# A change to a kernel

A Trainium2 kernel in raw Bass. Each change is traced through the code before it is run; then its result is given, and at the end why.

## The inputs

From the reference program:

~~~python
kernel_name = 'mk_dlrm_tower_d1_rec_r8_8b0d45'
~~~

The reference program's inputs, by name, type and shape:

~~~text
dense_ctx: float32 [2048, 16]
ids: int32 [2048, 39]
tbl_0: float32 [12500, 64]
tbl_1: float32 [125000, 64]
tbl_2: float32 [1000, 64]
tbl_3: float32 [1250, 64]
tbl_4: float32 [125000, 64]
tbl_5: float32 [1000, 64]
tbl_6: float32 [125000, 64]
tbl_7: float32 [1000, 64]
tbl_8: float32 [1000, 64]
tbl_9: float32 [1250, 64]
tbl_10: float32 [1250, 64]
tbl_11: float32 [12500, 64]
tbl_12: float32 [1000, 64]
tbl_13: float32 [12500, 64]
tbl_14: float32 [1000, 64]
tbl_15: float32 [1250, 64]
tbl_16: float32 [1250, 64]
tbl_17: float32 [1250, 64]
tbl_18: float32 [1250, 64]
tbl_19: float32 [1000, 64]
tbl_20: float32 [1000, 64]
tbl_21: float32 [12500, 64]
tbl_22: float32 [1000, 64]
tbl_23: float32 [1000, 64]
tbl_24: float32 [1250, 64]
tbl_25: float32 [12500, 64]
tbl_26: float32 [12500, 64]
tbl_27: float32 [1250, 64]
tbl_28: float32 [1000, 64]
tbl_29: float32 [1000, 64]
tbl_30: float32 [1000, 64]
tbl_31: float32 [12500, 64]
tbl_32: float32 [1000, 64]
tbl_33: float32 [1250, 64]
tbl_34: float32 [1250, 64]
tbl_35: float32 [1000, 64]
tbl_36: float32 [1250, 64]
tbl_37: float32 [1000, 64]
tbl_38: float32 [1000, 64]
W_top1: float32 [272, 512]
b_top1: float32 [512]
W_top2: float32 [512, 256]
b_top2: float32 [256]
W_top3: float32 [256, 1]
L0_rec_p_weight: float32 [4096, 256]
~~~

## The kernel

This version passes the check below. Lines that stand in the diff are not repeated here, as marked.

~~~python
import concourse.bass as bass
from concourse import mybir
from contextlib import ExitStack
BATCH = 2048
EMB = 64
OUTER = 256
HID1 = 512
HID2 = 256
DENSE = 16
P = 128
TILES = BATCH // P
CHUNK_TILES = 4
CHUNKS = TILES // CHUNK_TILES
# ... lines 14 to 45 stand in the diff
    ACT = mybir.ActivationFunctionType
    AX = mybir.AxisListType
    FIELDS = len(tables)
# ... lines 49 to 55 stand in the diff
        def ps(name, shape):
            return ctx.enter_context(nc.psum_tensor(name, shape, fp32))
        def sem(name):
# ... lines 59 to 75 stand in the diff
        z_sb = late[:, 0:2 * CB].rearrange("p (m b) -> p m b", m=2)
        h1_sb = late[:, 2 * CB:6 * CB].rearrange("p (m b) -> p m b", m=4)
        h2_sb = late[:, 6 * CB:8 * CB].rearrange("p (m b) -> p m b", m=2)
        w1_sb = sb("w1_sb", [P, OUTER // P, HID1], fp32)
        w1d_sb = sb("w1d_sb", [DENSE, HID1], fp32)
        w2_sb = sb("w2_sb", [P, HID1 // P, HID2], fp32)
        w3_sb = sb("w3_sb", [P, HID2 // P], fp32)
        b1_sb = sb("b1_sb", [P, HID1 // P], fp32)
        b2_sb = sb("b2_sb", [P, HID2 // P], fp32)
        dense_sb = sb("dense_sb", [P, TILES, DENSE], fp32)
        dense_t = sb("dense_t", [DENSE, TILES * P], fp32)
        hot_sum = sb("hot_sum", [P, CHUNK_TILES, EMB], fp32)
# ... lines 88 to 119 stand in the diff
        pair_w_ready = sem("pair_w_ready")
        hot_summed = sem("hot_summed")
        slot_free = sem("slot_free")
        s_ready = sem("s_ready")
        rep_done = sem("rep_done")
        rep_copied = sem("rep_copied")
        rot_done = sem("rot_done")
        prod_ready = sem("prod_ready")
        prod_used = sem("prod_used")
        z_copied = sem("z_copied")
        h1_done = sem("h1_done")
        h1_ready = sem("h1_ready")
        h2_done = sem("h2_done")
# ... lines 133 to 179 stand in the diff
            sp.wait_ge(out_landed, 16)
        @block.gpsimd
        def _(pool):
            with pool.Fori(0, CHUNKS // 2) as pair:
                for u in range(2 * CHUNK_TILES):
                    pool.wait_ge(index_landed[u], (pair + 1) * 16)
                    pool.wait_ge(slot_free, pair * (2 * CHUNK_TILES) + u + 1)
                    pool.sem_inc(tiles_begun, 1)
                    for g, f in enumerate(cold):
                        nc.gpsimd.indirect_dma_start(
                            out=gathered[:, u, g, :], out_offset=None, in_=tables[f],
                            in_offset=bass.IndirectOffsetOnAxis(ap=index[:, u, f:f + 1], axis=0),
# ... lines 192 to 197 stand in the diff
            with nc.allow_non_contiguous_dma(reason="a few hundred single elements"):
# ... lines 199 to 396 stand in the diff
                    for m in range(2):
                        last = nc.tensor.matmul(z_ps[:, m, :], wa[0:rows, k, m * P:(m + 1) * P],
                                                prod[0:rows, k % PRODS, :], start=k == 0, stop=k == PAIR_TILES - 1)
# ... lines 400 to 426 stand in the diff
def kernel(**inputs):
    import numpy as np
    import concourse.bacc as bacc
    from concourse.bass_utils import run_bass_kernel_spmd
    arrays = {f"in_{name}": np.ascontiguousarray(inputs[name]) for name in _INS}
    arrays["in_eye"] = np.eye(P, dtype=np.float32)
    lane = np.arange(P)[:, None]
    arrays["in_row_of"] = np.concatenate(
        [lane * j + np.arange(j)[None, :] for j in (SMALL_J, MID_J)], axis=1).astype(np.float32)
    nc = bacc.Bacc("TRN2", target_bir_lowering=False, num_devices=1)
    ap = {name: nc.dram_tensor(name, a.shape, mybir.dt.from_np(a.dtype), kind="ExternalInput").ap()
          for name, a in arrays.items()}
    y = nc.dram_tensor("y", (BATCH, 1), mybir.dt.float32, kind="ExternalOutput").ap()
    tower(nc, ap["in_dense_ctx"], ap["in_ids"], [ap[f"in_{t}"] for t in _TABLES], ap["in_W_top1"], ap["in_b_top1"],
          ap["in_W_top2"], ap["in_b_top2"], ap["in_W_top3"], ap["in_L0_rec_p_weight"], ap["in_eye"], ap["in_row_of"], y)
    return run_bass_kernel_spmd(nc, [arrays], core_ids=[0]).results[0]["y"]
~~~

## The check

Each version is built for the chip and then run in the instruction-level simulator with its race detector on. The run must end, and the outputs must be finite and agree with the reference within bounds. A version can fail by a data race, a semaphore race, a deadlock, NaN or inf, wrong values, a read of memory that it has not written, or a refusal by the build. The simulator fills memory that was never written with NaN and refuses most reads of bytes that still belong to an earlier tile.

## Change 1, to the kernel above

~~~diff
--- before.py
+++ after.py
@@ -14,32 +14,25 @@
 CB = CHUNK_TILES * P
 ROWS_P = 125
 SMALL_J, MID_J = 8, 10
-N_SMALL, N_MID = 16, 4
+N_SMALL, N_MID = 16, 2
 N_HOT = N_SMALL + N_MID
+HALF = N_SMALL // 2
+SEGMENTS = [(0, HALF, SMALL_J), (HALF, HALF, SMALL_J), (N_SMALL, N_MID, MID_J)]
 KT_CHUNK = N_SMALL * SMALL_J + N_MID * MID_J
+BUILT = [sum(n * j for _, n, j in SEGMENTS[:g]) for g in range(len(SEGMENTS))]
 PARTS = 3
 SLOTS = MID_J
 AHEAD = SMALL_J
-STAGES = 4
 ROTS = EMB // 2
 PAIR_TILES = ROTS // 2 + 1
 TURN = ROTS // 2
+WRAP = EMB - 2 * TURN + 1
 PRODS = 3
 def split_tables(rows):
     small = [f for f, r in enumerate(rows) if r == SMALL_J * ROWS_P][:N_SMALL]
     mid = [f for f, r in enumerate(rows) if r == MID_J * ROWS_P][:N_MID]
     hot = small + mid
     return hot, [f for f in range(len(rows)) if f not in hot]
-def pair_pieces(d0):
-    cut = [0] + ([TURN] if d0 == 0 else []) + [EMB - d0 - TURN + 1]
-    out = [(a, b - a, [(0, TURN, 0)]) for a, b in zip(cut, cut[1:])]
-    for i in range(cut[-1], min(EMB, EMB - d0)):
-        n = EMB - d0 - i
-        out.append((i, 1, [(0, n, 0), (n, TURN - n, EMB)]))
-    if d0:
-        out.append((EMB - d0, d0, [(0, TURN, EMB)]))
-    return out
-PIECES = {TURN: pair_pieces(TURN), 0: pair_pieces(0)}
 def tower(nc, dense_ctx, ids, tables, w1, b1, w2, b2, w3, w_pair, eye, row_of, out):
     fp32, bf16, fp16, i32 = mybir.dt.float32, mybir.dt.bfloat16, mybir.dt.float16, mybir.dt.int32
     ALU = mybir.AluOpType
@@ -49,7 +42,8 @@
     hot, cold = split_tables([t.shape[0] for t in tables])
     COLD = len(cold)
     J = [SMALL_J] * N_SMALL + [MID_J] * N_MID
-    KT0 = [sum(J[:n]) for n in range(N_HOT)]
+    ids_rows = nc.dram_tensor("ids_rows", (CHUNKS, N_HOT, CB), fp16)
+    around = nc.dram_tensor("around", (2, EMB - WRAP, 2 * TURN, OUTER), fp32)
     with ExitStack() as ctx:
         def sb(name, shape, dt):
             return ctx.enter_context(nc.sbuf_tensor(name, shape, dt))
@@ -59,17 +53,20 @@
             return ctx.enter_context(nc.semaphore(name))
         ids_sb = sb("ids_sb", [P, TILES, FIELDS], i32)
         index = sb("index", [P, 2 * CHUNK_TILES, FIELDS], i32)
-        ids_hot = sb("ids_hot", [P, CHUNKS * N_HOT + 2, CHUNK_TILES], fp16)
+        ids_hot = sb("ids_hot", [P, TILES, N_HOT], fp16)
+        ids_bc = sb("ids_bc", [P, N_HOT * CB], fp16)
         eye_sb = sb("eye_sb", [P, P], fp32)
         eye_h = sb("eye_h", [P, P], fp16)
         row_sb = sb("row_sb", [P, SMALL_J + MID_J], fp32)
-        stage = sb("stage", [P, STAGES, MID_J * EMB], fp32)
-        rest = sb("rest", [P, 2, MID_J * EMB], fp32)
-        parts = sb("parts", [P, KT_CHUNK, PARTS, EMB], bf16)
-        parts_flat = parts[:, :, :, :].rearrange("p k s e -> p (k s e)")
+        early = sb("early", [P, 4 * MID_J * EMB], fp32)
+        stage = early[:, 0:2 * MID_J * EMB].rearrange("p (h x) -> p h x", h=2)
+        rest = early[:, 2 * MID_J * EMB:].rearrange("p (h x) -> p h x", h=2)
+        prod = early[:, 0:PRODS * CB].rearrange("p (k b) -> p k b", k=PRODS)
+        s_rep = early[:, PRODS * CB:(PRODS + 1) * CB]
+        parts = sb("parts", [P, KT_CHUNK * PARTS * EMB], bf16)
         gathered = sb("gathered", [P, 2 * CHUNK_TILES, COLD, EMB], fp32)
-        ids_bc = sb("ids_bc", [P, 2, CB], fp16)
         onehot = sb("onehot", [P, SLOTS, CB], bf16)
+        ids_t = sb("ids_t", [N_HOT, TILES * P], fp16)
         wa = sb("wa", [P, PAIR_TILES, OUTER], fp32)
         late = sb("late", [P, PAIR_TILES * OUTER], fp32)
         wb = late[:, :].rearrange("p (k o) -> p k o", k=PAIR_TILES)
@@ -88,32 +85,32 @@
         cold_sum = sb("cold_sum", [P, CHUNK_TILES, EMB], fp32)
         s_ext = sb("s_ext", [P, CHUNK_TILES, 3, EMB], fp32)
         s_row = s_ext[:, :, :, :].rearrange("p t c e -> p t (c e)")
-        s_rep = sb("s_rep", [P, CB], fp32)
-        prod = sb("prod", [P, PRODS, CB], fp32)
         y_sb = sb("y_sb", [P, TILES], fp32)
-        acc_ps = ps("acc_ps", [P, 2, 512])
-        bc_ps = ps("bc_ps", [P, 2, 512])
+        acc_ps = ps("acc_ps", [P, 4, 512])
         rot_ps = ps("rot_ps", [P, 2, 512])
         z_ps = ps("z_ps", [P, 2, 512])
         ids_landed = sem("ids_landed")
         index_landed = [sem(f"index_landed{i}") for i in range(2 * CHUNK_TILES)]
         const_landed = sem("const_landed")
-        table_landed = [sem(f"table_landed{i}") for i in range(STAGES)]
+        table_landed = [sem(f"table_landed{i}") for i in range(2)]
         weight_landed = sem("weight_landed")
+        around_landed = sem("around_landed")
         pair_w_landed = sem("pair_w_landed")
         tile_landed = [sem(f"tile_landed{i}") for i in range(2 * CHUNK_TILES)]
         tiles_begun = sem("tiles_begun")
         out_landed = sem("out_landed")
         ids_hot_ready = sem("ids_hot_ready")
         eye_h_ready = sem("eye_h_ready")
+        ids_tr = sem("ids_tr")
+        ids_t_ready = sem("ids_t_ready")
+        ids_stored = sem("ids_stored")
+        ids_bc_landed = [sem(f"ids_bc_landed{i}") for i in range(2)]
         hi_ready = sem("hi_ready")
         rest_ready = sem("rest_ready")
         mid_ready = sem("mid_ready")
         lo_ready = sem("lo_ready")
         dense_tr = sem("dense_tr")
         dense_ready = sem("dense_ready")
-        bc_done = sem("bc_done")
-        bc_copied = sem("bc_copied")
         hot_ready = sem("hot_ready")
         hot_free = sem("hot_free")
         wb_cleared = sem("wb_cleared")
@@ -133,47 +130,60 @@
         h2_ready = sem("h2_ready")
         y_done = sem("y_done")
         y_copied = sem("y_copied")
-        PAIR_LOADS = 2 * (1 + sum(len(runs) for d in PIECES for _, _, runs in PIECES[d])) - 1
         COPIES = [[CHUNK_TILES * EMB, P], [0, 3], [1, EMB]]
+        PAIR_LOADS = 2 * (2 * 3 + 1)
         block = ctx.enter_context(nc.Block())
+        def segment_pairs(eng, g):
+            first, n, j = SEGMENTS[g]
+            return eng.Fori(0, n // 2), first, j
         @block.sync
         def _(sp):
-            ids_t = ids.rearrange("(p t) f -> p t f", p=P)
-            for u in range(2):
-                sp.dma_start(index[:, u, :], ids_t[:, u, :]).then_inc(index_landed[u], 16)
-            sp.dma_start(ids_sb[:, :, :], ids.rearrange("(p t) f -> p t f", p=P)).then_inc(ids_landed, 16)
+            ids_tiles = ids.rearrange("(p t) f -> p t f", p=P)
+            sp.dma_start(index[:, 0, :], ids_tiles[:, 0, :]).then_inc(index_landed[0], 16)
+            sp.dma_start(ids_sb[:, :, :], ids_tiles).then_inc(ids_landed, 16)
             sp.dma_start(eye_sb[:, :], eye).then_inc(const_landed, 16)
             sp.dma_start(row_sb[:, :], row_of).then_inc(const_landed, 16)
+            sp.dma_start(index[:, 1, :], ids_tiles[:, 1, :]).then_inc(index_landed[1], 16)
+            def load_table(n):
+                sp.dma_start(stage[0:ROWS_P, n % 2, 0:J[n] * EMB],
+                             tables[hot[n]].rearrange("(p j) e -> p (j e)", j=J[n])).then_inc(table_landed[n % 2], 16)
+            load_table(0)
+            load_table(1)
             sp.dma_start(dense_sb[:, :, :], dense_ctx.rearrange("(p t) f -> p t f", p=P)).then_inc(const_landed, 16)
             for u in range(2, 2 * CHUNK_TILES):
-                sp.dma_start(index[:, u, :], ids_t[:, u, :]).then_inc(index_landed[u], 16)
-            for n, f in enumerate(hot):
-                if n >= STAGES:
-                    sp.wait_ge(lo_ready, n - STAGES + 1)
-                sp.dma_start(stage[0:ROWS_P, n % STAGES, 0:J[n] * EMB],
-                             tables[f].rearrange("(p j) e -> p (j e)", j=J[n])).then_inc(table_landed[n % STAGES], 16)
+                sp.dma_start(index[:, u, :], ids_tiles[:, u, :]).then_inc(index_landed[u], 16)
+            steps = [(EMB, 1), (1, EMB)]
+            for a, (step_i, step_j) in enumerate(steps):
+                for half, j in enumerate((EMB - TURN, 0)):
+                    src = bass.AP(w_pair.tensor, (WRAP * step_i + j * step_j) * OUTER,
+                                  [[step_i * OUTER, EMB - WRAP], [step_j * OUTER, TURN], [1, OUTER]])
+                    sp.dma_start(around[a, :, half * TURN:(half + 1) * TURN, :], src).then_inc(around_landed, 16)
+            for n in range(2, N_HOT):
+                sp.wait_ge(rest_ready, n - 1)
+                load_table(n)
             sp.wait_ge(wb_cleared, 1)
-            def load_pairs(at, i, n, d, k, n_k, wrap):
-                j = i + d + k - wrap
-                for dst, base, step_i, step_k in ((wa, EMB * i + j, EMB + 1, 1), (wb, EMB * j + i, EMB + 1, EMB)):
-                    src = bass.AP(w_pair.tensor, base * OUTER, [[step_i * OUTER, n], [step_k * OUTER, n_k], [1, OUTER]])
-                    if dst is wb and d == 0 and k == 0:
-                        if n_k > 1:
-                            src = bass.AP(w_pair.tensor, (base + EMB) * OUTER,
-                                          [[step_i * OUTER, n], [step_k * OUTER, n_k - 1], [1, OUTER]])
-                            sp.dma_start(dst[at:at + n, 1:n_k, :], src).then_inc(pair_w_landed, 16)
-                    else:
-                        sp.dma_start(dst[at:at + n, k:k + n_k, :], src).then_inc(pair_w_landed, 16)
-            for at0, d in ((0, TURN), (EMB, 0)):
-                for i, n, runs in PIECES[d]:
-                    at = at0 + (i - (TURN if at0 else 0)) % EMB
-                    for k, n_k, wrap in runs:
-                        load_pairs(at, i, n, d, k, n_k, wrap)
-            load_pairs(0, 0, ROTS, TURN, TURN, 1, 0)
+            for a, (dst, (step_i, step_j)) in enumerate(zip((wa, wb), steps)):
+                for at, i, n, j, k0 in (
+                    (0, 0, WRAP, TURN, 0),
+                    (EMB - TURN, EMB - TURN, TURN, 0, 0),
+                    (EMB, TURN, WRAP, TURN, a),
+                    (P - TURN, 0, TURN, 0, a),
+                ):
+                    src = bass.AP(w_pair.tensor, (i * step_i + (j + k0) * step_j) * OUTER,
+                                  [[(step_i + step_j) * OUTER, n], [step_j * OUTER, TURN - k0], [1, OUTER]])
+                    sp.dma_start(dst[at:at + n, k0:TURN, :], src).then_inc(pair_w_landed, 16)
+                src = bass.AP(w_pair.tensor, ROTS * step_j * OUTER, [[(step_i + step_j) * OUTER, ROTS], [1, OUTER]])
+                sp.dma_start(dst[0:ROTS, TURN, :], src).then_inc(pair_w_landed, 16)
+            sp.wait_ge(around_landed, 16 * 4)
+            for a, dst in enumerate((wa, wb)):
+                for at, i, j, k0 in ((WRAP, WRAP, WRAP + TURN, 0), (EMB + WRAP, WRAP + TURN, WRAP + TURN, a)):
+                    src = bass.AP(around, ((a * (EMB - WRAP) + i - WRAP) * 2 * TURN + j + k0 - (EMB - TURN)) * OUTER,
+                                  [[(2 * TURN + 1) * OUTER, TURN - 1], [OUTER, TURN - k0], [1, OUTER]])
+                    sp.dma_start(dst[at:at + TURN - 1, k0:TURN, :], src).then_inc(pair_w_landed, 16)
             with sp.Fori(1, CHUNKS // 2) as pair:
                 for u in range(2 * CHUNK_TILES):
                     sp.wait_ge(tile_landed[u], pair * (16 * COLD))
-                    sp.dma_start(index[:, u, :], ids_t[:, bass.ds(pair * (2 * CHUNK_TILES) + u, 1), :]
+                    sp.dma_start(index[:, u, :], ids_tiles[:, bass.ds(pair * (2 * CHUNK_TILES) + u, 1), :]
                                  .rearrange("p t f -> p (t f)")).then_inc(index_landed[u], 16)
             sp.wait_ge(y_copied, CHUNKS)
             sp.dma_start(out.rearrange("(p t) o -> p (t o)", p=P), y_sb[:, :]).then_inc(out_landed, 16)
@@ -192,6 +202,39 @@
                         ).then_inc(tile_landed[u], 16)
         @block.scalar
         def _(act):
+            act.wait_ge(ids_tr, 1)
+            nc.scalar.activation(ids_t[:, :], z_ps[0:N_HOT, :, :].rearrange("p m b -> p (m b)").bitcast(fp16),
+                                 ACT.Copy).then_inc(ids_t_ready, 1)
+            act.wait_ge(ids_t_ready, 1)
+            act.dma_start(ids_rows[:, :, :].rearrange("c n b -> n c b"),
+                          ids_t[:, :].rearrange("n (c b) -> n c b", b=CB)).then_inc(ids_stored, 16)
+            def load_ids(c, part):
+                first, n = ((0, HALF), (HALF, N_HOT - HALF))[part]
+                if c:
+                    act.wait_ge(hot_ready, (c - 1) * KT_CHUNK + (BUILT[1], KT_CHUNK)[part])
+                src = bass.AP(ids_rows, (c * N_HOT + first) * CB, [[0, P], [1, n * CB]])
+                act.dma_start(ids_bc[:, first * CB:(first + n) * CB], src).then_inc(ids_bc_landed[part], 16)
+            def part_of(kt, j, s):
+                return parts[0:ROWS_P, bass.ds(kt * (PARTS * EMB), j * PARTS * EMB)]\
+                    .rearrange("p (j s e) -> p j s e", s=PARTS, e=EMB)[:, :, s, :]
+            def split(g):
+                loop, first, j = segment_pairs(act, g)
+                with loop as m:
+                    for h in range(2):
+                        kt = m * (2 * j) + (BUILT[g] + h * j)
+                        act.wait_ge(table_landed[h], m * 16 + (first // 2 + 1) * 16)
+                        nc.scalar.activation(part_of(kt, j, 0), stage[0:ROWS_P, h, 0:j * EMB]
+                                             .rearrange("p (j e) -> p j e", e=EMB), ACT.Copy).then_inc(hi_ready, 1)
+                        act.wait_ge(rest_ready, m * 2 + (first + h + 1))
+                        nc.scalar.activation(part_of(kt, j, 1), rest[0:ROWS_P, h, 0:j * EMB]
+                                             .rearrange("p (j e) -> p j e", e=EMB), ACT.Copy).then_inc(mid_ready, 1)
+            act.wait_ge(ids_stored, 16)
+            load_ids(0, 0)
+            load_ids(0, 1)
+            split(0)
+            load_ids(1, 0)
+            for g in (1, 2):
+                split(g)
             act.dma_start(w1_sb[:, :, :], w1[0:OUTER, :].rearrange("(k p) m -> p k m", p=P)).then_inc(weight_landed, 16)
             act.dma_start(w1d_sb[:, :], w1[OUTER:OUTER + DENSE, :]).then_inc(weight_landed, 16)
             act.dma_start(w2_sb[:, :, :], w2.rearrange("(k p) m -> p k m", p=P)).then_inc(weight_landed, 16)
@@ -199,198 +242,212 @@
                 act.dma_start(w3_sb[:, :], w3.rearrange("(k p) o -> p (k o)", p=P)).then_inc(weight_landed, 16)
                 act.dma_start(b1_sb[:, :], b1.rearrange("(k p) -> p k", p=P)).then_inc(weight_landed, 16)
                 act.dma_start(b2_sb[:, :], b2.rearrange("(k p) -> p k", p=P)).then_inc(weight_landed, 16)
-            def high(n):
-                act.wait_ge(table_landed[n % STAGES], 16 * (n // STAGES + 1))
-                nc.scalar.activation(
-                    parts[0:ROWS_P, KT0[n]:KT0[n] + J[n], 0, :],
-                    stage[0:ROWS_P, n % STAGES, 0:J[n] * EMB].rearrange("p (j e) -> p j e", e=EMB),
-                    ACT.Copy).then_inc(hi_ready, 1)
-            def middle(n):
-                act.wait_ge(rest_ready, n + 1)
-                nc.scalar.activation(
-                    parts[0:ROWS_P, KT0[n]:KT0[n] + J[n], 1, :],
-                    rest[0:ROWS_P, n % 2, 0:J[n] * EMB].rearrange("p (j e) -> p j e", e=EMB),
-                    ACT.Copy).then_inc(mid_ready, 1)
-            high(0)
-            for n in range(N_HOT):
-                if n + 1 < N_HOT:
-                    high(n + 1)
-                middle(n)
+            load_ids(1, 1)
             for c in range(CHUNKS):
                 act.wait_ge(dense_tr, c + 1)
-                nc.scalar.activation(dense_t[:, c * CB:(c + 1) * CB], bc_ps[0:DENSE, c % 2, :], ACT.Copy)\
+                nc.scalar.activation(dense_t[:, c * CB:(c + 1) * CB], z_ps[0:DENSE, c % 2, :], ACT.Copy)\
                     .then_inc(dense_ready, 1)
-            def copy_ids(table, h, built):
-                act.wait_ge(bc_done, table + 1)
-                if built is not None:
-                    act.wait_ge(hot_ready, built)
-                nc.scalar.activation(ids_bc[:, h, :], bc_ps[:, h, :], ACT.Copy).then_inc(bc_copied, 1)
-            copy_ids(0, 0, None)
-            copy_ids(1, 1, None)
+            def hidden1(c):
+                for m in range(4):
+                    act.wait_ge(h1_done, 4 * c + m + 1)
+                    nc.scalar.activation(h1_sb[:, m, :], z_ps[:, m % 2, :], ACT.Relu, bias=b1_sb[:, m:m + 1])\
+                        .then_inc(h1_ready, 1)
+            def hidden2(c):
+                for m in range(2):
+                    act.wait_ge(h2_done, 2 * c + m + 1)
+                    nc.scalar.activation(h2_sb[:, m, :], z_ps[:, m, :], ACT.Relu, bias=b2_sb[:, m:m + 1])\
+                        .then_inc(h2_ready, 1)
+            def output(c):
+                act.wait_ge(y_done, c + 1)
+                nc.scalar.activation(y_sb[:, c * CHUNK_TILES:(c + 1) * CHUNK_TILES],
+                                     acc_ps[:, 2 * ((c + 1) % 2), 0:CHUNK_TILES], ACT.Copy).then_inc(y_copied, 1)
             act.wait_ge(weight_landed, 16 * 6)
-            with act.Fori(0, CHUNKS) as c:
-                with act.Fori(0, N_SMALL // 2) as m:
-                    for h in range(2):
-                        copy_ids(c * N_HOT + m * 2 + (h + 2), h, c * KT_CHUNK + m * (2 * SMALL_J) + (h + 1) * SMALL_J)
-                with act.Fori(0, N_MID // 2) as m:
-                    for h in range(2):
-                        copy_ids(c * N_HOT + m * 2 + (N_SMALL + h + 2), h,
-                                 c * KT_CHUNK + m * (2 * MID_J) + (N_SMALL * SMALL_J + (h + 1) * MID_J))
+            for c in range(CHUNKS):
+                if c + 2 < CHUNKS:
+                    load_ids(c + 2, 0)
+                    load_ids(c + 2, 1)
+                if c:
+                    hidden1(c - 1)
                 act.wait_ge(rep_done, c + 1)
-                act.wait_ge(prod_ready, c * PAIR_TILES)
                 nc.scalar.activation(s_rep[0:EMB, :], rot_ps[0:EMB, 1, :], ACT.Copy)
                 act.wait_ge(rot_done, c * PAIR_TILES + 1)
                 nc.scalar.activation(s_rep[EMB:P, :], rot_ps[EMB:P, 0, :], ACT.Copy).then_inc(rep_copied, 1)
-                act.wait_ge(prod_used, c * PAIR_TILES + (PAIR_TILES + PRODS))
+                if c:
+                    hidden2(c - 1)
+                    output(c - 1)
+                act.wait_ge(prod_used, (c + 1) * PAIR_TILES)
                 for m in range(2):
                     nc.scalar.activation(z_sb[:, m, :], z_ps[:, m, :], ACT.Copy).then_inc(z_copied, 1)
-                for m in range(4):
-                    act.wait_ge(h1_done, 4 * c + m + 1)
-                    src = rot_ps[:, m, :] if m < 2 else z_ps[:, m - 2, :]
-                    nc.scalar.activation(h1_sb[:, m, :], src, ACT.Relu, bias=b1_sb[:, m:m + 1]).then_inc(h1_ready, 1)
-                for m in range(2):
-                    act.wait_ge(h2_done, 2 * c + m + 1)
-                    nc.scalar.activation(h2_sb[:, m, :], rot_ps[:, m, :], ACT.Relu, bias=b2_sb[:, m:m + 1])\
-                        .then_inc(h2_ready, 1)
-                act.wait_ge(y_done, c + 1)
-                nc.scalar.activation(y_sb[:, bass.ds(c * CHUNK_TILES, CHUNK_TILES)], z_ps[:, 0, 0:CHUNK_TILES],
-                                     ACT.Copy).then_inc(y_copied, 1)
+            hidden1(CHUNKS - 1)
+            hidden2(CHUNKS - 1)
+            output(CHUNKS - 1)
         @block.vector
         def _(dve):
             dve.sem_inc(slot_free, 2 * CHUNK_TILES)
-            nc.vector.memset(ids_hot[:, CHUNKS * N_HOT:, :], 0.0)
             nc.vector.memset(wb[EMB:P, 0, :], 0.0).then_inc(wb_cleared, 1)
             dve.wait_ge(ids_landed, 16)
             for n, f in enumerate(hot):
-                last = nc.vector.tensor_copy(
-                    ids_hot[:, 0:CHUNKS * N_HOT, :].rearrange("p (c n) t -> p c n t", n=N_HOT)[:, :, n, :],
-                    ids_sb[:, :, f].rearrange("p (c t) -> p c t", t=CHUNK_TILES))
+                last = nc.vector.tensor_copy(ids_hot[:, :, n], ids_sb[:, :, f])
             last.then_inc(ids_hot_ready, 1)
             dve.wait_ge(const_landed, 16 * 3)
             nc.vector.tensor_copy(eye_h[:, :], eye_sb[:, :]).then_inc(eye_h_ready, 1)
-            for n in range(N_HOT):
-                j, st, r = J[n], stage[0:ROWS_P, n % STAGES, 0:J[n] * EMB], rest[0:ROWS_P, n % 2, 0:J[n] * EMB]
-                st = st.rearrange("p (j e) -> p j e", e=EMB)
-                r = r.rearrange("p (j e) -> p j e", e=EMB)
-                dve.wait_ge(hi_ready, n + 1)
-                nc.vector.tensor_tensor(r, st, parts[0:ROWS_P, KT0[n]:KT0[n] + j, 0, :], ALU.subtract)\
-                    .then_inc(rest_ready, 1)
-                dve.wait_ge(rest_ready, n + 1)
-                dve.wait_ge(mid_ready, n + 1)
-                nc.vector.tensor_tensor(parts[0:ROWS_P, KT0[n]:KT0[n] + j, 2, :], r,
-                                        parts[0:ROWS_P, KT0[n]:KT0[n] + j, 1, :], ALU.subtract).then_inc(lo_ready, 1)
-            def build(table, tile, h, j_count, row0):
-                dve.wait_ge(bc_copied, table + 1)
-                for j in range(j_count):
-                    dve.wait_ge(hot_free, tile + j + 1)
-                    nc.vector.tensor_scalar(onehot[0:ROWS_P, j, :], ids_bc[0:ROWS_P, h, :],
-                                            row_sb[0:ROWS_P, row0 + j:row0 + j + 1], None,
-                                            ALU.is_equal).then_inc(hot_ready, 1)
-            with dve.Fori(0, CHUNKS // 2) as pair:
-                for q in range(2):
-                    c = pair * 2 + q
-                    with dve.Fori(0, N_SMALL // 2) as m:
+            def remainders(g, m, h, j, first):
+                n, kt = m * 2 + (first + h + 1), m * (2 * j) + (BUILT[g] + h * j)
+                whole = parts[0:ROWS_P, bass.ds(kt * (PARTS * EMB), j * PARTS * EMB)]\
+                    .rearrange("p (j s e) -> p j s e", s=PARTS, e=EMB)
+                st = stage[0:ROWS_P, h, 0:j * EMB].rearrange("p (j e) -> p j e", e=EMB)
+                r = rest[0:ROWS_P, h, 0:j * EMB].rearrange("p (j e) -> p j e", e=EMB)
+                dve.wait_ge(hi_ready, n)
+                nc.vector.tensor_tensor(r, st, whole[:, :, 0, :], ALU.subtract).then_inc(rest_ready, 1)
+                dve.wait_ge(rest_ready, n)
+                dve.wait_ge(mid_ready, n)
+                nc.vector.tensor_tensor(whole[:, :, 2, :], r, whole[:, :, 1, :], ALU.subtract).then_inc(lo_ready, 1)
+            def build(c):
+                for g in range(len(SEGMENTS)):
+                    loop, first, j_count = segment_pairs(dve, g)
+                    if g < 2:
+                        dve.wait_ge(ids_bc_landed[g], 16 * (c + 1))
+                    with loop as m:
                         for h in range(2):
-                            build(c * N_HOT + m * 2 + h, c * KT_CHUNK + m * (2 * SMALL_J) + h * SMALL_J, h, SMALL_J, 0)
-                    with dve.Fori(0, N_MID // 2) as m:
-                        for h in range(2):
-                            build(c * N_HOT + N_SMALL + m * 2 + h,
-                                  c * KT_CHUNK + N_SMALL * SMALL_J + m * (2 * MID_J) + h * MID_J, h, MID_J, SMALL_J)
-                    if q == 0:
-                        with dve.If(pair < 1):
-                            dve.wait_ge(pair_w_landed, 16 * PAIR_LOADS)
-                            nc.vector.tensor_tensor(wa[:, 0:PAIR_TILES - 1, :], wa[:, 0:PAIR_TILES - 1, :],
-                                                    wb[:, 0:PAIR_TILES - 1, :], ALU.add)
-                            nc.vector.tensor_tensor(wa[0:ROTS, PAIR_TILES - 1, :], wa[0:ROTS, PAIR_TILES - 1, :],
-                                                    wb[0:ROTS, PAIR_TILES - 1, :], ALU.add).then_inc(pair_w_ready, 1)
-                    dve.wait_ge(hot_free, (c + 1) * KT_CHUNK + AHEAD)
-                    for b in range(2):
-                        last = nc.vector.tensor_reduce(
-                            hot_sum[:, 2 * b:2 * b + 2, :],
-                            acc_ps[:, b, 0:2 * PARTS * EMB].rearrange("p (t s e) -> p t e s", t=2, s=PARTS), AX.X, ALU.add)
-                    last.then_inc(hot_summed, 1)
-                    for u in range(CHUNK_TILES):
-                        slot = q * CHUNK_TILES + u
-                        dve.wait_ge(tile_landed[slot], (pair + 1) * (16 * COLD))
-                        nc.vector.tensor_reduce(cold_sum[:, u, :], gathered[:, slot, :, :].rearrange("p g e -> p e g"),
-                                                AX.X, ALU.add).then_inc(slot_free, 1)
-                        dve.wait_ge(slot_free, c * CHUNK_TILES + (2 * CHUNK_TILES + u + 1))
-                        dve.wait_ge(hot_summed, c + 1)
-                        nc.vector.tensor_tensor(s_ext[:, u, :, :], bass.AP(cold_sum, u * EMB, COPIES),
-                                                bass.AP(hot_sum, u * EMB, COPIES), ALU.add).then_inc(s_ready, 1)
-                    dve.wait_ge(rep_copied, c + 1)
-                    for k in range(PAIR_TILES):
-                        rows = P if k < PAIR_TILES - 1 else ROTS
-                        dve.wait_ge(rot_done, c * PAIR_TILES + k + 1)
-                        dve.wait_ge(prod_used, c * PAIR_TILES + k + 1)
-                        nc.vector.tensor_tensor(prod[0:rows, k % PRODS, :], rot_ps[0:rows, k % 2, :],
-                                                s_rep[0:rows, :], ALU.mult).then_inc(prod_ready, 1)
+                            if c == 0:
+                                remainders(g, m, h, j_count, first)
+                            for j in range(j_count):
+                                dve.wait_ge(hot_free, m * (2 * j_count) + (c * KT_CHUNK + BUILT[g] + h * j_count + j + 1))
+                                nc.vector.tensor_scalar(
+                                    onehot[0:ROWS_P, j, :],
+                                    ids_bc[0:ROWS_P, bass.ds(m * (2 * CB) + (first + h) * CB, CB)],
+                                    row_sb[0:ROWS_P, (j_count - SMALL_J) * SMALL_J // 2 + j:
+                                           (j_count - SMALL_J) * SMALL_J // 2 + j + 1],
+                                    None, ALU.is_equal).then_inc(hot_ready, 1)
+            def sums(c):
+                dve.wait_ge(hot_free, (c + 1) * KT_CHUNK + AHEAD)
+                for b in range(2):
+                    last = nc.vector.tensor_reduce(
+                        hot_sum[:, 2 * b:2 * b + 2, :],
+                        acc_ps[:, 2 * (c % 2) + b, 0:2 * PARTS * EMB].rearrange("p (t s e) -> p t e s", t=2, s=PARTS),
+                        AX.X, ALU.add)
+                last.then_inc(hot_summed, 1)
+                for u in range(CHUNK_TILES):
+                    slot = c % 2 * CHUNK_TILES + u
+                    dve.wait_ge(tile_landed[slot], (c // 2 + 1) * 16 * COLD)
+                    nc.vector.tensor_reduce(cold_sum[:, u, :], gathered[:, slot, :, :].rearrange("p g e -> p e g"),
+                                            AX.X, ALU.add).then_inc(slot_free, 1)
+                    dve.wait_ge(slot_free, c * CHUNK_TILES + 2 * CHUNK_TILES + u + 1)
+                    dve.wait_ge(hot_summed, c + 1)
+                    nc.vector.tensor_tensor(s_ext[:, u, :, :], bass.AP(cold_sum, u * EMB, COPIES),
+                                            bass.AP(hot_sum, u * EMB, COPIES), ALU.add).then_inc(s_ready, 1)
+            def products(c):
+                dve.wait_ge(rep_copied, c + 1)
+                for k in range(PAIR_TILES):
+                    rows = P if k < PAIR_TILES - 1 else ROTS
+                    dve.wait_ge(rot_done, c * PAIR_TILES + k + 1)
+                    if c * PAIR_TILES + k >= PRODS:
+                        dve.wait_ge(prod_used, c * PAIR_TILES + k + 1 - PRODS)
+                    nc.vector.tensor_tensor(prod[0:rows, k % PRODS, :], rot_ps[0:rows, k % 2, :],
+                                            s_rep[0:rows, :], ALU.mult).then_inc(prod_ready, 1)
+            build(0)
+            for c in range(CHUNKS):
+                if c + 1 < CHUNKS:
+                    build(c + 1)
+                if c == 0:
+                    dve.wait_ge(pair_w_landed, 16 * PAIR_LOADS)
+                    nc.vector.tensor_tensor(wa[:, 0:TURN, :], wa[:, 0:TURN, :], wb[:, 0:TURN, :], ALU.add)
+                    nc.vector.tensor_tensor(wa[0:ROTS, TURN, :], wa[0:ROTS, TURN, :], wb[0:ROTS, TURN, :], ALU.add)\
+                        .then_inc(pair_w_ready, 1)
+                sums(c)
+                products(c)
         @block.tensor
         def _(pe):
             pe.sem_inc(hot_free, AHEAD)
-            pe.sem_inc(prod_used, PRODS)
-            pe.wait_ge(const_landed, 16 * 3)
+            pe.wait_ge(ids_hot_ready, 1)
+            pe.wait_ge(eye_h_ready, 1)
+            ids_ps = z_ps[0:N_HOT, :, :].rearrange("p m b -> p (m b)").bitcast(fp16)
+            for t in range(TILES):
+                last = nc.tensor.transpose(ids_ps[:, t * P:(t + 1) * P], ids_hot[:, t, :], eye_h[:, :])
+            last.then_inc(ids_tr, 1)
+            def look_up(c):
+                for g in range(len(SEGMENTS)):
+                    first, n, j_count = SEGMENTS[g]
+                    def pair_of_tables(m, begin):
+                        for h in range(2):
+                            if c == 0:
+                                pe.wait_ge(lo_ready, m * 2 + (first + h + 1))
+                            for j in range(j_count):
+                                kt = m * (2 * j_count) + (BUILT[g] + h * j_count + j)
+                                pe.wait_ge(hot_ready, kt + (c * KT_CHUNK + 1))
+                                for u in range(CHUNK_TILES):
+                                    at = (u % 2) * PARTS * EMB
+                                    last = nc.tensor.matmul(
+                                        acc_ps[:, 2 * (c % 2) + u // 2, at:at + PARTS * EMB],
+                                        onehot[0:ROWS_P, j, u * P:(u + 1) * P],
+                                        parts[0:ROWS_P, bass.ds(kt * (PARTS * EMB), PARTS * EMB)],
+                                        start=begin and h == 0 and j == 0 and u % 2 == 0, stop=False,
+                                        skip_group_check=True)
+                                last.then_inc(hot_free, 1)
+                    if g == 0:
+                        pair_of_tables(0, True)
+                    with pe.Fori(1 if g == 0 else 0, n // 2) as m:
+                        pair_of_tables(m, False)
+            def rotate(bank, turn, rows, signal):
+                for u in range(CHUNK_TILES):
+                    last = nc.tensor.transpose(rot_ps[0:rows, bank, u * P:(u + 1) * P],
+                                               s_row[:, u, turn:turn + rows], eye_sb[:, :])
+                last.then_inc(signal, 1)
+            def rotate_tile(k):
+                rotate(k % 2, TURN + k, P if k < PAIR_TILES - 1 else ROTS, rot_done)
+            def hidden1(c):
+                for m in range(4):
+                    pe.wait_ge(z_copied, 2 * c + 2)
+                    if m >= 2:
+                        pe.wait_ge(h1_ready, 4 * c + m - 1)
+                    nc.tensor.matmul(z_ps[:, m % 2, :], w1d_sb[:, m * P:(m + 1) * P], dense_t[:, c * CB:(c + 1) * CB],
+                                     start=True, stop=False)
+                    for k in range(2):
+                        last = nc.tensor.matmul(z_ps[:, m % 2, :], w1_sb[:, k, m * P:(m + 1) * P], z_sb[:, k, :],
+                                                start=False, stop=k == 1)
+                    last.then_inc(h1_done, 1)
+            def hidden2(c):
+                for m in range(2):
+                    for k in range(4):
+                        pe.wait_ge(h1_ready, 4 * c + max(k + 1, 3 + m))
+                        last = nc.tensor.matmul(z_ps[:, m, :], w2_sb[:, k, m * P:(m + 1) * P], h1_sb[:, k, :],
+                                                start=k == 0, stop=k == 3)
+                    last.then_inc(h2_done, 1)
+            def output(c):
+                pe.wait_ge(h2_ready, 2 * c + 2)
+                for u in range(CHUNK_TILES):
+                    for k in range(2):
+                        last = nc.tensor.matmul(acc_ps[:, 2 * ((c + 1) % 2), u:u + 1], h2_sb[:, k, u * P:(u + 1) * P],
+                                                w3_sb[:, k:k + 1], start=k == 0, stop=k == 1)
+                last.then_inc(y_done, 1)
+            look_up(0)
+            pe.wait_ge(ids_t_ready, 1)
             for c in range(CHUNKS):
                 if c >= 2:
                     pe.wait_ge(dense_ready, c - 1)
                 for u in range(CHUNK_TILES):
-                    last = nc.tensor.transpose(bc_ps[0:DENSE, c % 2, u * P:(u + 1) * P],
+                    last = nc.tensor.transpose(z_ps[0:DENSE, c % 2, u * P:(u + 1) * P],
                                                dense_sb[:, c * CHUNK_TILES + u, :], eye_sb[:, :])
                 last.then_inc(dense_tr, 1)
-            pe.wait_ge(dense_ready, CHUNKS)
-            pe.wait_ge(ids_hot_ready, 1)
-            pe.wait_ge(eye_h_ready, 1)
-            def spread(table, h):
-                for u in range(CHUNK_TILES):
-                    idx = ids_hot[:, :, :].rearrange("p n t -> p (n t)")[:, bass.ds(table * CHUNK_TILES + u, 1)]
-                    last = nc.tensor.matmul(bc_ps[:, h, u * P:(u + 1) * P], idx.to_broadcast([P, P]), eye_h[:, :],
-                                            start=True, stop=True)
-                last.then_inc(bc_done, 1)
-            spread(0, 0)
-            spread(1, 1)
-            pe.wait_ge(lo_ready, N_HOT)
-            def look_up(tile, kt, j_count, first):
-                for j in range(j_count):
-                    pe.wait_ge(hot_ready, tile + j + 1)
-                    for u in range(CHUNK_TILES):
-                        at = (u % 2) * PARTS * EMB
-                        last = nc.tensor.matmul(
-                            acc_ps[:, u // 2, at:at + PARTS * EMB], onehot[0:ROWS_P, j, u * P:(u + 1) * P],
-                            parts_flat[0:ROWS_P, bass.ds((kt + j) * (PARTS * EMB), PARTS * EMB)],
-                            start=first and j == 0 and u % 2 == 0, stop=False, skip_group_check=True)
-                    last.then_inc(hot_free, 1)
-            with pe.Fori(0, CHUNKS) as c:
-                pe.wait_ge(s_ready, c * CHUNK_TILES)
-                for h in range(2):
-                    pe.wait_ge(bc_copied, c * N_HOT + h + 1)
-                    spread(c * N_HOT + h + 2, h)
-                    look_up(c * KT_CHUNK + h * SMALL_J, h * SMALL_J, SMALL_J, h == 0)
-                with pe.Fori(1, N_SMALL // 2) as m:
-                    for h in range(2):
-                        pe.wait_ge(bc_copied, c * N_HOT + m * 2 + h + 1)
-                        spread(c * N_HOT + m * 2 + h + 2, h)
-                        look_up(c * KT_CHUNK + m * (2 * SMALL_J) + h * SMALL_J, m * (2 * SMALL_J) + h * SMALL_J, SMALL_J, False)
-                with pe.Fori(0, N_MID // 2) as m:
-                    for h in range(2):
-                        pe.wait_ge(bc_copied, c * N_HOT + N_SMALL + m * 2 + h + 1)
-                        spread(c * N_HOT + N_SMALL + m * 2 + h + 2, h)
-                        kt = N_SMALL * SMALL_J + m * (2 * MID_J) + h * MID_J
-                        look_up(c * KT_CHUNK + kt, kt, MID_J, False)
-                def rotate(bank, turn, rows, signal):
-                    for u in range(CHUNK_TILES):
-                        last = nc.tensor.transpose(rot_ps[0:rows, bank, u * P:(u + 1) * P],
-                                                   s_row[:, u, turn:turn + rows], eye_sb[:, :])
-                    last.then_inc(signal, 1)
-                def rotate_tile(k):
-                    rotate(k % 2, TURN + k, P if k < PAIR_TILES - 1 else ROTS, rot_done)
+            for c in range(CHUNKS):
+                if c + 1 < CHUNKS:
+                    if c >= 2:
+                        pe.wait_ge(y_copied, c - 1)
+                    look_up(c + 1)
+                if c:
+                    hidden1(c - 1)
                 pe.wait_ge(s_ready, (c + 1) * CHUNK_TILES)
-                pe.wait_ge(h2_ready, 2 * c)
                 rotate(1, 0, P, rep_done)
                 rotate_tile(0)
+                if c:
+                    hidden2(c - 1)
                 pe.wait_ge(rep_copied, c + 1)
                 rotate_tile(1)
-                pe.wait_ge(y_copied, c)
-                pe.wait_ge(pair_w_ready, 1)
+                if c:
+                    output(c - 1)
+                else:
+                    pe.wait_ge(dense_ready, CHUNKS)
+                    pe.wait_ge(pair_w_ready, 1)
                 for k in range(PAIR_TILES):
                     rows = P if k < PAIR_TILES - 1 else ROTS
                     pe.wait_ge(prod_ready, c * PAIR_TILES + k + 1)
@@ -400,27 +457,9 @@
                     last.then_inc(prod_used, 1)
                     if k + 2 < PAIR_TILES:
                         rotate_tile(k + 2)
-                for m in range(4):
-                    dst = rot_ps[:, m, :] if m < 2 else z_ps[:, m - 2, :]
-                    nc.tensor.matmul(dst, w1d_sb[:, m * P:(m + 1) * P], dense_t[:, bass.ds(c * CB, CB)],
-                                     start=True, stop=False)
-                    for k in range(2):
-                        pe.wait_ge(z_copied, 2 * c + 2)
-                        last = nc.tensor.matmul(dst, w1_sb[:, k, m * P:(m + 1) * P], z_sb[:, k, :],
-                                                start=False, stop=k == 1)
-                    last.then_inc(h1_done, 1)
-                for m in range(2):
-                    for k in range(4):
-                        pe.wait_ge(h1_ready, 4 * c + k + 1)
-                        last = nc.tensor.matmul(rot_ps[:, m, :], w2_sb[:, k, m * P:(m + 1) * P], h1_sb[:, k, :],
-                                                start=k == 0, stop=k == 3)
-                    last.then_inc(h2_done, 1)
-                pe.wait_ge(h2_ready, 2 * c + 2)
-                for u in range(CHUNK_TILES):
-                    for k in range(2):
-                        last = nc.tensor.matmul(z_ps[:, 0, u:u + 1], h2_sb[:, k, u * P:(u + 1) * P], w3_sb[:, k:k + 1],
-                                                start=k == 0, stop=k == 1)
-                last.then_inc(y_done, 1)
+            hidden1(CHUNKS - 1)
+            hidden2(CHUNKS - 1)
+            output(CHUNKS - 1)
 _FIELDS = 39
 _TABLES = [f"tbl_{f}" for f in range(_FIELDS)]
 _INS = ["dense_ctx", "ids"] + _TABLES + ["W_top1", "b_top1", "W_top2", "b_top2", "W_top3", "L0_rec_p_weight"]
~~~

### Trace

1. Hunks in order.
   - Constants: N_MID 4 to 2, SEGMENTS, BUILT, WRAP; `pair_pieces` goes.
   - DRAM scratch `ids_rows` and `around` appear.
   - SBUF: `early` overlays stage, rest, prod and s_rep; `ids_bc` holds 18 tables; `ids_t` is new.
   - PSUM: acc 4 banks, rot 2, z 2; bc_ps goes.
   - Semaphores: ids_tr, ids_t_ready, ids_stored, ids_bc_landed, around_landed are new; bc_done and bc_copied go.
   - SP: table loads gated by rest_ready; pair loads rewritten.
   - ACT: transposed ids stored and reloaded broadcast; split loops; hidden layers one chunk late.
   - DVE: remainders interleaved with build; build(c+1) precedes sums(c).
   - PE: fp16 id transposes, look_up one chunk ahead, layer outputs moved to z_ps and acc_ps.

2. Does it fit? KT_CHUNK = 128+20 = 148 and COLD = 21. Bytes per partition: index, ids_sb, ids_hot 4320; ids_bc 18432; eyes and row 840; early 10240; parts 56832; gathered 43008; onehot 10240; ids_t 4096; wa and late 34816; w1, w1d, w2 10240; small weights 32; dense_sb 1024; dense_t 8192; sums and s_ext 5120; y 64. The sum is 207496. The Trainium skill's SBUF page gives about 208 KiB usable, 212992. PSUM is exactly 8 banks. Space closes.

3. Are the id transposes legal and complete? `z_ps[0:N_HOT]` as fp16 is 18 by 2048; tile t takes 256 bytes, eight per bank, with none crossing. Input, identity and output are all fp16. The skill's PSUM page has 2-byte transposes writing pairs in whole words, and 128 aligned elements satisfy that. Ids stay below 1250, exact in fp16. The removed PE wait on const_landed is covered: eye_h is made after DVE waits const_landed 48, and PE waits eye_h_ready, so eye_sb and dense_sb have landed. ACT reads z_ps after ids_tr; dense transposes overwrite it only after ids_t_ready.

4. Who writes ids_bc before its reads? ids_t goes to ids_rows, ACT waits `ids_stored, 16`, then load_ids fills tables 0-7 and 8-17. Column c*512 + u*128 + b matches tile 4c+u. DVE waits ids_bc_landed[g] at 16*(c+1) for g = 0 and 1; g = 2 lies in part 1.
   Reuse: load_ids(1,0) waits hot_ready 64, which is all of segment 0 in chunk 0; load_ids(1,1) waits 148; load_ids(2,0) waits 148+64; load_ids(3,1) waits 444. Each follows the last read of what it overwrites, and no two loads of one part are in flight together.

5. Can the table split race on stage or rest? load_table(n) waits `rest_ready, n - 1`, so tables 0..n-2 are subtracted, and the stage slot n%2 is finished by ACT (hi_ready preceded it) and DVE. Waits on table_landed: n=0 needs 16, n=8 needs 80 (fifth load of h=0), n=16 needs 144 (ninth). rest[h] is rewritten after DVE waited mid_ready for n-2. PE waits lo_ready m*2+first+h+1, which implies hi and mid. kt starts are 0, 64, 128, and the last is 128+10+9 = 147. Closed.

6. Does `early` let prod or s_rep overwrite live data? prod ends at element 1536, s_rep at 2048, of 2560. First s_rep write follows rep_done, which follows s_ready, which follows build(0) and hence every remainder. prod follows that. Later, the dropped ACT wait on prod_ready matters: s_rep for chunk c is written after rep_done c+1, which needs sums(c), issued after products(c-1) on the DVE's in-order queue. The new prod_used test asks c*17+k-2, so the slot k%3 inside a chunk is free; across a chunk edge everything in flight is covered by the previous prod_used waits and rep_done.

7. Correction to the last sentence: 17 is not a multiple of 3, so at c=1, k=0 the slot 0 was last used at k=15 of chunk 0. The wait asks 15 uses, that is k=14. PE reads k=15 before the z loop ends, though, and then issues rotate(1,...) for c=1; rep_done comes after those matmuls on PE, whose matmuls complete in program order by the skill's TensorE page. rep_copied therefore covers every older prod read.

8. Onehot slots: hot_free starts at 8, so tile kt needs tile kt-8 consumed. Small slots repeat after 8, mid after 10, and mid to small after 10; all are covered. The row column is (10-8)*8//2 = 8 for mid.

9. Accumulator banks. look_up(c) uses 2(c%2) and the next; output(c) uses 2((c+1)%2). look_up(2) overwrites banks 0-1 after PE waited s_ready 4, past sums(0). output(0) writes bank 2 after s_ready 8, past sums(1). look_up(3) overwrites it after y_copied 1. output(1) on bank 0 follows sums(2). output(3) reuses bank 0 after h2_ready 8, incremented by ACT long after its FIFO read for output(1). The first matmul in each bank has start at u%2 == 0; odd u finds cleared bits and overwrites.

10. z_ps and rot_ps. hidden1(c) waits z_copied 2c+2; m=2 waits h1_ready 4c+1, m=3 waits 4c+2. hidden2 m=0 waits at least 4c+3 (bank 0 read), m=1 waits 4c+4. The next z accumulation follows output(c-1), which waited h2_ready 2c. For c=0 it follows dense_ready 4. rot bank 1 for rep is rewritten after s_ready, past products(c-1). weight_landed is waited by ACT before rep_copied, so PE has weights. h1_sb, h2_sb and z_sb each wait on their PE readers through h2_done, y_done, h1_done.

11. Pair weights. Partition r<64 needs i=r, j=r+16+k mod 64; r>=64 needs i=r+16 mod 64, j=i+k. Direct loads cover rows 0-32, 48-63, 64-96, 112-127. `around` holds i=33..63 and j=48..63,0..15; rows 33-47 start at i=33, jj=1 and end at i=47, jj=30; rows 97-111 start at i=49, jj=1 and end at 63, jj=30. Row step 33 advances i and j together. For wb at r>=64, k0=1 leaves the zeroed column. Tile 16 is j=i+32. Loads are 10+4 = 14 = PAIR_LOADS, and 4 around loads are waited at 64.

12. Deadlock? ACT in c=0 waits hot_ready 296, needing build(1) and look_up(1); PE reaches look_up(1) after dense transposes that ACT has already served. In c=1 ACT waits 444, needing look_up(2), which PE runs before hidden1(0). In c=2 build(3) has load_ids(3) issued in c=1. The hidden2 and rep_copied order agrees on both engines. No cycle appears.

13. The forecast is a pass. The riskiest new access is s_rep and prod over the old stage/rest bytes and their reuse across chunks, closed by `act.wait_ge(rep_done, c + 1)` and `dve.wait_ge(rep_copied, c + 1)`. The remaining risk is a builder rule on the fp16 view of PSUM.

Verdict before the run: it passes the check (chance of passing: 83 in 100).

### Result

The version passed the check.

## Why change 1 passed

A near version deadlocked:

~~~text
DeadlockException: Deadlock detected!
simulate(): machine quiescent with 21 timeline(s) still parked — deadlock:
  Core 0: DVE waits for PE, PE waits for ACT, ACT waits for DVE.
  The program has branches, so an instruction said to be still to come may never run.
  Core 0: DVE is stuck at I-5710 (FusedRegOps, just before kernel.py:316): hot_free (Sem139) is 8 and must be >= 9. PE I-2312 (Matmult, kernel.py:388) would add 1, but comes 12 instructions after I-2298, where PE is stuck; 271 more instructions would add to it.
  Core 0: PE 
~~~

From that version to this one:

~~~diff
--- before.py
+++ after.py
@@ -243,9 +243,9 @@
                 act.dma_start(b1_sb[:, :], b1.rearrange("(k p) -> p k", p=P)).then_inc(weight_landed, 16)
                 act.dma_start(b2_sb[:, :], b2.rearrange("(k p) -> p k", p=P)).then_inc(weight_landed, 16)
+            load_ids(1, 1)
             for c in range(CHUNKS):
                 act.wait_ge(dense_tr, c + 1)
                 nc.scalar.activation(dense_t[:, c * CB:(c + 1) * CB], z_ps[0:DENSE, c % 2, :], ACT.Copy)\
                     .then_inc(dense_ready, 1)
-            load_ids(1, 1)
             def hidden1(c):
                 for m in range(4):
@@ -366,12 +366,4 @@
                 last = nc.tensor.transpose(ids_ps[:, t * P:(t + 1) * P], ids_hot[:, t, :], eye_h[:, :])
             last.then_inc(ids_tr, 1)
-            pe.wait_ge(ids_t_ready, 1)
-            for c in range(CHUNKS):
-                if c >= 2:
-                    pe.wait_ge(dense_ready, c - 1)
-                for u in range(CHUNK_TILES):
-                    last = nc.tensor.transpose(z_ps[0:DENSE, c % 2, u * P:(u + 1) * P],
-                                               dense_sb[:, c * CHUNK_TILES + u, :], eye_sb[:, :])
-                last.then_inc(dense_tr, 1)
             def look_up(c):
                 for g in range(len(SEGMENTS)):
@@ -430,4 +422,12 @@
                 last.then_inc(y_done, 1)
             look_up(0)
+            pe.wait_ge(ids_t_ready, 1)
+            for c in range(CHUNKS):
+                if c >= 2:
+                    pe.wait_ge(dense_ready, c - 1)
+                for u in range(CHUNK_TILES):
+                    last = nc.tensor.transpose(z_ps[0:DENSE, c % 2, u * P:(u + 1) * P],
+                                               dense_sb[:, c * CHUNK_TILES + u, :], eye_sb[:, :])
+                last.then_inc(dense_tr, 1)
             for c in range(CHUNKS):
                 if c + 1 < CHUNKS:
~~~

The easiest place to break is start-up, where ACT, DVE and PE need each other table by table. DVE runs ahead of PE by only `pe.sem_inc(hot_free, AHEAD)`, 8 one-hots. Table 0 uses them all, so the first one-hot of table 1 waits for hot_free 9, which only the first tile of `look_up(0)` supplies. The remainders of table 2 follow that on DVE's queue, and ACT's `split(0)` waits `rest_ready` 3 for them.

The placement of `look_up(0)` before the dense transposes keeps this alive. Chunk 0's lookup waits only on `lo_ready` and `hot_ready`, which DVE supplies, and nothing in it waits on the dense copies that ACT issues after all its splits.

In the near version the dense loop stood before `look_up(0)`. Its trip c = 2 waits `dense_ready` 1. The message prints the ring: DVE at hot_free 8, needing 9, with the PE Matmult I-2312 that would add to it standing behind I-2298, where PE is stuck; PE waits for ACT, and ACT for DVE. The message is cut before it names the other two waits; likely they are `dense_ready` on PE and `rest_ready` 3 in `split(0)` on ACT. The deciding rule comes from the code and the message: each engine's stream stops at an unmet wait.

The trace in hindsight. The forecast was right. Step 12 decided the deadlock question, but it began at `hot_ready` 296 in the chunk loop and took the dense transposes as already served. It did not trace start-up, where `hot_free` 9 needs `look_up(0)` while ACT is still in `split(0)`; step 8 had the count of 8 but did not tie it to ACT. Step 13 named the `early` overlay as riskiest, and the near run shows that the order on PE was a real risk too. The pass settles step 13's doubt about the fp16 view of PSUM for build and simulator; the chip is not run.

To carry over. When table preparation is interleaved with one-hot building under a small run-ahead count, trace the first two or three tables across all engines, and check that the consumer's work comes before any wait that the preparing engine serves only after its whole preparation.
